# A change to a kernel

A Trainium2 kernel in raw Bass. Each change is traced through the code before it is run; then its result is given, and at the end why.

## The inputs

From the reference program:

~~~python
kernel_name = 'mk_cond_resid_d2_seqx_r2_a05498'
_drawn_inputs = setup_inputs
def setup_inputs(seed: int=0):
    np.random.seed(seed)
    _w = jnp.asarray
    def _rec_inputs():
        import jax
        import jax.numpy as jnp
        _rk = jax.random.key(seed)
        x = -0.000125 + 0.9999 * jax.random.normal(jax.random.fold_in(_rk, 1), (32, 128, 512), jnp.float32)
        _lenS = 128 - jax.random.randint(jax.random.fold_in(_rk, 7), (32,), 0, max(1, 128 // 4) + 1, jnp.int32)
        _lenS2 = 128 - jax.random.randint(jax.random.fold_in(_rk, 8), (32,), 0, max(1, 128 // 4) + 1, jnp.int32)
        cond_1024 = -0.00493535 + 1.00056 * jax.random.normal(jax.random.fold_in(_rk, 11), (32, 512), jnp.float32)
        return (x, cond_1024)
    x, cond_1024 = _rec_inputs()
    def _L0_cond_setup():
        import jax, jax.numpy as jnp
        import numpy as np
        N, T, D, H = (64, 256, 512, 512)
        key = jax.random.key(seed)
        k1, k2, k3, k4 = jax.random.split(key, 4)
        x = jax.random.normal(k1, (N, T, D), dtype=jnp.float32)
        h0 = jax.random.normal(k2, (N, H), dtype=jnp.float32)
        Wx = jax.random.normal(k3, (D, H), dtype=jnp.float32) / np.sqrt(D)
        Wh = jax.random.normal(k4, (H, H), dtype=jnp.float32) / np.sqrt(H)
        b = jnp.zeros((H,), dtype=jnp.float32)
        return {'x': x, 'h0': h0, 'Wx': Wx, 'Wh': Wh, 'b': b}
    _L0_cond_all = _L0_cond_setup()
    _L0_cond_in = {k: v for k, v in _L0_cond_all.items() if k in ('Wx', 'Wh', 'b')}
    del _L0_cond_all
    def _L1_cond_setup():
        import jax, jax.numpy as jnp
        import numpy as np
        import math
        N, T, D, H = (64, 256, 512, 512)
        key = jax.random.key(seed)
        k1, k2, k3, k4 = jax.random.split(key, 4)
        x = jax.random.normal(k1, (N, T, D), dtype=jnp.float32)
        h0 = jax.random.normal(k2, (N, H), dtype=jnp.float32)
        Wx = jax.random.normal(k3, (D, 4 * H), dtype=jnp.float32) / math.sqrt(D)
        Wh = jax.random.normal(k4, (H, 4 * H), dtype=jnp.float32) / math.sqrt(H)
        b = jnp.zeros((4 * H,), dtype=jnp.float32)
        return {'x': x, 'h0': h0, 'Wx': Wx, 'Wh': Wh, 'b': b}
    _L1_cond_all = _L1_cond_setup()
    _L1_cond_in = {k: v for k, v in _L1_cond_all.items() if k in ('Wx', 'Wh', 'b')}
    del _L1_cond_all
    return {'x': x, 'cond_1024': cond_1024, 'L0_cond_Wx': _L0_cond_in['Wx'], 'L0_cond_Wh': _L0_cond_in['Wh'], 'L0_cond_b': _L0_cond_in['b'], 'L1_cond_Wx': _L1_cond_in['Wx'], 'L1_cond_Wh': _L1_cond_in['Wh'], 'L1_cond_b': _L1_cond_in['b']}
def setup_inputs(seed=0):
    import zlib
    import numpy as np
    out = dict(_drawn_inputs(seed))
    spreads = {'L0_cond_b': (0.0, 0.1), 'L1_cond_b': (0.0, 0.295)}
    factors = {}
    for name, (base, spread) in spreads.items():
        noise = np.random.default_rng([zlib.crc32(name.encode()), seed]).standard_normal(out[name].shape)
        drawn = base * np.exp(spread * noise) if base else spread * noise
        out[name] = jnp.asarray(drawn.astype(out[name].dtype))
    for name, factor in factors.items():
        out[name] = (out[name] * factor).astype(out[name].dtype)
    return out
~~~

## The kernel

This version passes the check below. Parts that the changes do not touch are left out, as marked.

~~~python
from contextlib import ExitStack
import concourse.bass as bass
from concourse import mybir
ALU = mybir.AluOpType
ACT = mybir.ActivationFunctionType
F32 = mybir.dt.float32
F16 = mybir.dt.float16
BF16 = mybir.dt.bfloat16
I32 = mybir.dt.int32
P = 128
TG = 4
DMA = 16
LAG = 7
# ... lines 14 to 17 left out
S2 = 20
G2 = S2 // TG
S3 = 120
R0 = 14
RG = R0 // TG
RS = R0 + 2
def rnn_lstm_kernel(nc, x, h0, WxR, WhR, bR, WxL, WhL, bL, out):
    B, T, D = x.shape
    H = WhR.shape[0]
    J = H // P
    G = WhL.shape[1] // H
    GH = G * H
    GU = G * P
    NG = T // TG
    assert D == H and B * J == P and TG * B == P and J == TG and GU == 512 and B == 32
    ctx = ExitStack()
    with ctx:
        def sb(name, shape, dt=F32):
            return ctx.enter_context(nc.sbuf_tensor(name, shape, dt))
        def bank(name):
            return ctx.enter_context(nc.psum_tensor(name, [P, 512], F32))
        def sem(name):
            return ctx.enter_context(nc.semaphore(name))
        whl_raw = [sb(f"whl_raw{k}", [P, GH]) for k in range(J)]
        wxl_raw = [sb(f"wxl_raw{k}", [P, GH]) for k in range(J)]
# ... lines 43 to 46 left out
        bias_l = sb("bias_l", [P, GU])
# ... lines 48 to 61 left out
        pre_l = sb("pre_l", [P, GU])
        gates = sb("gates", [P, GU])
# ... lines 64 to 76 left out
        ident = sb("ident", [P, P])
# ... lines 78 to 90 left out
        g_inverses = sb("g_inverses", [P, 6, NG])
# ... lines 92 to 95 left out
        unscale, unscale_r = g_products[:, 0, :], g_products[:, 3, :]
        g_scale, g_scale_r = g_inverses[:, 1:3, :], g_inverses[:, 4:6, :]
        OF_H, OF_X = 0, 1
        X_PEAK = 7
        R_PEAK = 8 + NG
        bias_rows_l, bias_rows_r, spread_j = pre_l[0:J, :], pre_r[0:J, :], gates[0:J, 0:P]
# ... lines 102 to 106 left out
        tw = {n: t_halves(home) for n, home in zip((1, 2, 3, 4), (whl_raw[0], whl_raw[1], whl_raw[2], wr_raw[OF_X]))}
        yA = [wr_raw[OF_H][:, i * 8 * P:(i + 1) * 8 * P].rearrange("p (a k q b) -> p a k q b", a=8, k=2, q=2) for i in range(2)]
# ... lines 109 to 120 stand in the diff
        s_bias_l = sem("bias_l_loaded")
# ... lines 122 to 149 left out
        rnn_pre = sem("rnn_preactivation")
# ... lines 151 to 171 left out
        xl_mm = sem("xl_product")
# ... lines 173 to 194 stand in the diff
        lstm_c = sem("lstm_c")
        lstm_h = sem("lstm_h")
        lstm_hT = sem("lstm_h_turned")
        lstm_hi = sem("lstm_h_high")
# ... lines 199 to 204 stand in the diff
        END = T + LAG
# ... lines 206 to 213 left out
        BATCH_AT = [SCALE_AT[OF_X], 12] + [TG * g - 6 for g, _ in BATCHES[2:BY_PRODUCT]] + [TG * g - 7 for g, _ in BATCHES[BY_PRODUCT:]]
# ... lines 215 to 225 left out
        W_HIGH_LATE_AT = {8: [(OF_X, 0)]}
# ... lines 227 to 233 stand in the diff
        Y_HALVES_AT.update({4 * g + 4: g for g in range(G1 + 1, G2)})
# ... lines 235 to 238 left out
        TURN_FIRST = range(R0, S2 + LAG - 1)
# ... lines 240 to 245 left out
        def group_scales(eng, g):
            eng.wait_ge(scale_step, X_STEPS * (batch_of(g) + 1))
        def y_turned(g):
            return yT[g if g < 3 else (g - 3) % 2]
        def pair_at(k):
# ... lines 251 to 262 stand in the diff
            return 0 if g < 4 else g // 4
# ... lines 264 to 277 left out
        def t_block(n, chunk):
            rows = wxl_raw[chunk if n in (1, 3) else 2 + chunk]
            return rows[:, 0:GH // 2] if n in (1, 4) else rows[:, GH // 2:GH]
        raw = [whl_raw, wxl_raw]
        split = [whl, wxl]
        def wait(eng, s, value):
            if value > 0:
                eng.wait_ge(s, value)
# ... lines 286 to 295 stand in the diff
        def sliced_dram(t, first):
# ... lines 297 to 304 left out
        def input_product_done(eng, s):
            if s == 0:
                eng.wait_ge(lstm_mm, 1)
            elif s > 0:
                eng.wait_ge(xl_mm, s)
        def x_loaded(eng, g):
            eng.wait_ge(x_in[g % NX], DMA * J * (g // NX + 1))
        def store_last(eng, j):
            done = stored if j < 2 else stored_by_act
            eng.dma_start(sliced_dram(out, T - TG)[j][:, TG - 1, :], xb[(NG - 1) % NX][quarter(j), TG - 1, :]).then_inc(done, DMA)
        block = ctx.enter_context(nc.Block())
        def load_x(eng, g):
            for j, src in enumerate(sliced_dram(x, g * TG)):
                eng.dma_start(xb[g % NX][quarter(j), :, :], src).then_inc(x_in[g % NX], DMA)
        @block.sync
        def _(sp):
# ... lines 321 to 372 left out
        def _(pool):
# ... lines 374 to 379 left out
            def add_out(s):
# ... lines 381 to 384 left out
                nc.gpsimd.tensor_tensor(xb[g % NX][:, t, :], xb[g % NX][:, t, :], h_l[s % 2][:, :], ALU.add).then_inc(out_done, 1)
            def add_y(r):
                g, t = group(r)
                if t == 0:
                    x_loaded(pool, g)
                    pool.wait_ge(x_turned, g + 1)
                    wait(pool, x_peaked, g + 1 - G1)
                pool.wait_ge(rnn_h, r + 1)
                nc.gpsimd.tensor_tensor(xb[g % NX][:, t, :], xb[g % NX][:, t, :], h_r[r % 2][:, :], ALU.add).then_inc(y_done, 1)
            def add_bias_r16(r):
                pool.wait_ge(r16_out, r - R0 + 1)
                nc.gpsimd.tensor_tensor(xr[r % 2][:, :], xr[r % 2][:, :], bias_r, ALU.add).then_inc(r16_sum, 1)
            def t_piece(i):
# ... lines 398 to 401 left out
                if i % 8 == 0:
                    wait(pool, t_made, i)
                top, bottom = wxl_raw[chunk], wxl_raw[2 + chunk]
                left, right = slice(cols, cols + HALF), slice(GH // 2 + cols, GH // 2 + cols + HALF)
# ... lines 406 to 408 left out
                             4: (bottom[:, left], bottom[:, left], bottom[:, right])}[n]
# ... lines 410 to 417 stand in the diff
            def y_in_blocks(s):
                done = 4 * ((s - S2) // 2)
                pool.wait_ge(yT_done, s + 2)
                y_block(s, 4, 0, 1, ALU.add)
                y_block(s, 6, 2, 0, ALU.subtract)
                pool.wait_ge(y_blocks, done + 1)
# ... lines 424 to 435 stand in the diff
                    if t == 0:
                        pool.wait_ge(x_turned, g + 1)
                        if g < G2 + 2:
                            pool.wait_ge(r_split, 6)
                            pool.wait_ge(rnn_mm, R0)
# ... lines 441 to 444 left out
                    nc.gpsimd.tensor_tensor(yA[g % 2][:, first:first + 2, :, t // 2, :],
                                            xT[g % 2][:, :, t, :].rearrange("p (a k) b -> p a k b", a=2),
                                            hT_r[:, :, :].rearrange("p (a k) b -> p a k b", a=2), ALU.add).then_inc(yT_done, 1)
                    return
                if t == 0:
                    pool.wait_ge(x_turned, g + 1)
                    if g == 2:
                        pool.wait_ge(lstm_mm, N0)
# ... lines 453 to 459 left out
                        pool.wait_ge(y_split, g - 1 - G1)
# ... lines 461 to 466 stand in the diff
                    add_bias_r16(k)
                for i in T_MADE_AT.get(k, []):
# ... lines 469 to 477 stand in the diff
                    add_y(k)
        @block.scalar
        def _(act):
# ... lines 481 to 485 left out
            nc.scalar.activation(table_first[:, :], ones[:, 0:1], ACT.Sigmoid)
            act.wait_ge(bias_mm, 1)
            nc.scalar.activation(bias_r, ps_l[2][:, 0:P], ACT.Copy).then_inc(bias_done, 1)
            def bias_of_l():
                act.wait_ge(bias_mm, 2)
                nc.scalar.activation(bias_l[:, :], ps_l[1][:, :], ACT.Copy).then_inc(bias_done, 1)
            def seed_step_0():
                act.wait_ge(bias_done, 2)
                act.wait_ge(banks_written, 1)
                nc.scalar.activation(ps_l[0][:, :], bias_l[:, :], ACT.Copy).then_inc(l0_seeded, 1)
            def x16_hi(g):
# ... lines 497 to 500 left out
                nc.scalar.activation(x16[0][g % 2][:, :, :], xT[g % 2][:, :, :, :].rearrange("p k t b -> p k (t b)"), ACT.Copy,
                                     scale=g_scale_r[:, OF_X, g:g + 1]).then_inc(x16_high, 1)
            def y_scale(g):
# ... lines 504 to 507 left out
                nc.scalar.activation(y, y, ACT.Copy, scale=m_scale[:, :]).then_inc(y_scaled, 1)
            def y_hi(g):
                act.wait_ge(yT_done, TG * (g + 1))
                group_scales(act, g)
                if g == G1:
                    act.wait_ge(lstm_mm, N0)
# ... lines 514 to 516 left out
                nc.scalar.activation(in_halves(y16[0][g % 2], g), in_f32(g), ACT.Copy,
                                     scale=g_scale[:, OF_X, g:g + 1]).then_inc(y_high, 1)
            def y_pair_hi(s):
                g, t = group(s)
                act.wait_ge(yT_done, s + 2)
                act.wait_ge(y_blocks, 4 * ((s - S2) // 2 + 1))
                group_scales(act, g)
                act.wait_ge(t_split, 4)
                wait(act, pair_mm, (s - S2) // 2 - 3)
                nc.scalar.activation(y_pair(yS[0][g % 2], t), y_pair_f32(g, t), ACT.Copy,
                                     scale=g_scale[:, OF_X, g:g + 1]).then_inc(y_high, 1)
            def t_block_high(n, chunk):
                act.wait_ge(t_made, 8 * T_ORDER.index(n) + 4 * (chunk + 1))
                act.wait_ge(y_split, y_splits(TG * 2))
                if n == 4:
                    act.wait_ge(r_split, 6)
# ... lines 533 to 569 stand in the diff
                                     accum_out=peaks[:, J * of + k:J * of + k + 1]).then_inc(w_peaked[of], 1)
            def peak_by_act(g):
# ... lines 572 to 574 left out
                else:
                    act.wait_ge(w_split[OF_H], J)
                    act.wait_ge(lstm_mm, N0)
                    scratch = whl_raw[1][:, (g - 3) * HALF:(g - 2) * HALF].bitcast(BF16)
# ... lines 579 to 584 left out
            def weight_high(of, k):
                act.wait_ge(w_step[of], W_STEPS)
                nc.scalar.activation(split[of][0][k][:, :], raw[of][k][:, :], ACT.Copy,
                                     scale=w_scale[:, of:of + 1]).then_inc(w_high[of], 1)
            def rnn_weight_high(of):
                act.wait_ge(r_step, R_STEPS)
                for dst, src in r_parts(wr[of][0], wr_raw[of]):
                    nc.scalar.activation(dst, src, ACT.Copy, scale=r_scale[:, of:of + 1]).then_inc(r_high[of], 1)
            def other_half_out(r):
# ... lines 594 to 597 left out
                nc.scalar.activation(xr[r % 2][64:128, :], ps_r[r % 2][0:64, P:2 * P], ACT.Copy,
                                     scale=unscale_r[0:64, g:g + 1]).then_inc(r16_out, 1)
# ... lines 600 to 604 left out
            def seed_r(r):
# ... lines 606 to 610 left out
                nc.scalar.activation(ps_r[r % 2][:, 0:2 * P], bias_r_0[:, :], ACT.Copy,
                                     scale=g_inverses[:, 3, g:g + 1]).then_inc(r_seeded, 1)
            def rnn_h_hi(r):
# ... lines 614 to 617 left out
                nc.scalar.activation(hT_r_hi[:, :, :], hT_r[:, :, :], ACT.Copy, scale=g_scale_r[:, OF_H, g:g + 1]).then_inc(rnn_hi, 1)
            def seed_l(s):
                g, _ = group(s)
# ... lines 621 to 623 left out
                sums_taken(act, s - 4)
                if s >= S1:
                    group_scales(act, g)
                nc.scalar.activation(ps_l[s % 4][:, :], bias_l[:, :], ACT.Copy,
                                     scale=m_scale[:, :] if s < S1 else g_inverses[:, 0, g:g + 1]).then_inc(l_seeded, 1)
            def gates_from_psum(s):
                act.wait_ge(lstm_mm, s + 1)
                wait(act, lstm_h, s)
                sums = ps_l[s % 4]
# ... lines 633 to 644 stand in the diff
            def rnn_tanh(r):
                if r < R0:
                    act.wait_ge(rnn_mm, r + 1)
                else:
                    act.wait_ge(rnn_pre, r + 1 - R0)
                wait(act, y_done, r - 1)
                nc.scalar.activation(h_r[r % 2][:, :], ps_r[r % 2][:, 0:P] if r < R0 else pre_r[:, :], ACT.Tanh).then_inc(rnn_h, 1)
# ... lines 652 to 668 stand in the diff
                        seed_l(k - LAG + 2)
# ... lines 670 to 675 left out
                    if k in R_HIGH_AT:
# ... lines 677 to 683 stand in the diff
                if k in Y_HALVES_AT:
                    y_hi(Y_HALVES_AT[k])
                if k < T:
                    rnn_tanh(k)
                if k + 2 < R0:
# ... lines 689 to 691 left out
                if k == 1:
# ... lines 693 to 704 stand in the diff
                    rnn_h_hi(k)
# ... lines 706 to 720 left out
            act.wait_ge(out_done, T)
# ... lines 722 to 724 left out
        def _(dve):
# ... lines 726 to 755 left out
            def y_pair_lo(s):
                g, t = group(s)
                dve.wait_ge(y_high, y_splits(s))
                nc.vector.scalar_tensor_tensor(out=y_pair(yS[1][g % 2], t), in0=y_pair_f32(g, t), scalar=g_scale[:, OF_X, g:g + 1],
                                               in1=y_pair(yS[0][g % 2], t), op0=ALU.mult, op1=ALU.subtract).then_inc(y_split, 1)
# ... lines 761 to 824 left out
            def x_power(i):
                (first, count), done = BATCHES[i], scale_step
                cols = slice(first, first + count)
                if i < BY_PRODUCT:
                    dve.wait_ge(peaks_all, exchange_x(i) + 1)
                    at = P + J if i == 0 else P
# ... lines 831 to 844 left out
            def x_products(i):
# ... lines 846 to 851 left out
                nc.vector.tensor_tensor(g_products[:, :, cols], g_power[:, cols].unsqueeze(1).broadcast_to(shape),
                                        factors[:, :].unsqueeze(2).broadcast_to(shape), ALU.mult).then_inc(scale_step, 1)
            def x_inverses(i):
# ... lines 855 to 857 left out
                nc.vector.reciprocal(g_inverses[:, :, cols], g_products[:, :, cols]).then_inc(scale_step, 1)
# ... lines 859 to 862 left out
            def rnn_weight_low(of):
                dve.wait_ge(r_high[of], 3)
                for (dst, src), (high, _) in zip(r_parts(wr[of][1], wr_raw[of]), r_parts(wr[of][0], wr_raw[of])):
                    nc.vector.scalar_tensor_tensor(out=dst, in0=src, scalar=r_scale[:, of:of + 1],
                                                   in1=high, op0=ALU.mult, op1=ALU.subtract).then_inc(r_split, 1)
            def weight_low(of, k):
                dve.wait_ge(w_high[of], k + 1)
                nc.vector.scalar_tensor_tensor(out=split[of][1][k][:, :], in0=raw[of][k][:, :], scalar=w_scale[:, of:of + 1],
                                               in1=split[of][0][k][:, :], op0=ALU.mult, op1=ALU.subtract).then_inc(w_split[of], 1)
            def t_block_low(n, chunk):
# ... lines 873 to 898 stand in the diff
                wait(dve, lstm_c, s)
                nc.vector.tensor_tensor(fc[:, :], gates[:, P:2 * P], c[:, :], ALU.mult).then_inc(lstm_fc, 1)
                dve.wait_ge(lstm_act, 4 * s + 2)
                nc.vector.tensor_tensor(ig[:, :], gates[:, 0:P], gates[:, 3 * P:GU], ALU.mult).then_inc(lstm_fc, 1)
                dve.wait_ge(lstm_fc, 2 * s + 2)
                nc.vector.tensor_tensor(c[:, :], fc[:, :], ig[:, :], ALU.add).then_inc(lstm_c, 1)
            def hidden(s):
                n, m = s + 1, s + 2 - N0
                dve.wait_ge(lstm_act, 4 * s + 4)
                if N0 <= n < T:
# ... lines 909 to 911 left out
                    wait(dve, lstm_hT_hi, m - 1)
                    nc.vector.scalar_tensor_tensor(out=h_hi[:, :], in0=gates[:, 2 * P:3 * P], scalar=factor, in1=tanh_c[:, :],
                                                   op0=ALU.mult, op1=ALU.mult).then_inc(lstm_hi, 1)
                    dve.wait_ge(lstm_hi, m)
                    dve.wait_ge(lstm_mm, n)
                    nc.vector.transpose(hT_hi[:, :, :], by_chunk(h_hi[:, :])).then_inc(lstm_hT_hi, 1)
                wait(dve, out_done, s - 1)
                if n == T:
                    dve.wait_ge(y_done, T)
                nc.vector.tensor_tensor(h_l[s % 2][:, :], gates[:, 2 * P:3 * P], tanh_c[:, :], ALU.mult).then_inc(lstm_h, 1)
# ... lines 922 to 959 left out
            for k in range(END):
# ... lines 961 to 987 left out
                for n_t, chunk in T_LOW_AT.get(k, []):
# ... lines 989 to 994 stand in the diff
                    rnn_weight_low(R_LOW_AT[k])
                if LAG <= k and k in TURN_X_AT:
                    turn_x(TURN_X_AT[k])
                for g in PEAK_AT.get(k, []):
# ... lines 999 to 1005 stand in the diff
                if k == ROW_SCALE_AT:
# ... lines 1007 to 1012 stand in the diff
                    rnn_weight_scale()
# ... lines 1014 to 1029 left out
        def _(pe):
# ... lines 1031 to 1078 left out
            def recurrent_halves(s):
# ... lines 1080 to 1093 left out
                parts_of(1, (1, 0)).then_inc(lstm_mm, 1)
            def product_l(s):
# ... lines 1096 to 1110 left out
                for y_part, w_part in ((0, 0), (0, 1), (1, 0)):
                    for k in range(J):
                        for j in range(J):
                            last = nc.tensor.matmul(ps_l[s % 4][quarter(j), :], y16[y_part][g % 2][:, k, t * B:(t + 1) * B],
                                                    gate_slice(wxl[w_part][k], j), start=False, stop=False, skip_group_check=True)
                last.then_inc(xl_mm, 1)
            def block_product(p, n, parts, done=None):
# ... lines 1118 to 1124 stand in the diff
                        weights = wxl[w_part][k][:, 0:GH // 2]
                    elif n == 2:
                        weights = wxl[w_part][2 + k][:, 0:GH // 2]
                    elif n == 3:
                        weights = wxl[w_part][2 + k][:, GH // 2:GH]
                    else:
                        weights = tw[{4: 4, 5: 1, 6: 2, 7: 3}[n]][w_part][:, k, :]
                    weights = weights.rearrange("p (g j u) -> p j g u", g=2, j=J)
                    for j in range(J):
                        last = nc.tensor.matmul(at[quarter(j), :], stationary, weights[:, j, :, :], start=False,
                                                stop=(y_part == 1 and k == 1), skip_group_check=True)
# ... lines 1136 to 1168 stand in the diff
                if r == 0:
# ... lines 1170 to 1172 left out
                wait(pe, r_seeded, r - 1)
                for k in range(J):
                    for j in range(J):
                        last = nc.tensor.matmul(ps_r[r % 2][quarter(j), 0:P], xT[g % 2][:, k, t, :],
# ... lines 1177 to 1229 left out
            def spread_peaks(exchange, n):
# ... lines 1231 to 1233 left out
                nc.tensor.matmul(ps_pk[:, P:P + n], ones[0:n, :], peak_diag[0:n, 0:n], start=True, stop=True).then_inc(peaks_all, 1)
            def next_product_r(r):
                if r < R0:
                    product_r(r)
                elif r < T:
                    product_r16(r)
            def fill(to, n):
                halves = ident[:, :].bitcast(F16)
                for _ in range(n):
                    last = nc.tensor.matmul(to[:, :], halves[:, 0:P], halves.unsqueeze(1).broadcast_to([P, 2, 2 * P]), start=True,
                                            stop=True)
# ... lines 1245 to 1251 stand in the diff
            for r in (0, 1):
                nc.tensor.matmul(ps_r[r][:, 0:P], spread_j, bias_rows_r, start=True, stop=True)
            pe.wait_ge(s_bias_l, DMA)
            nc.tensor.matmul(ps_l[1][:, :], spread_j, bias_rows_l, start=True, stop=True).then_inc(bias_mm, 1)
            pe.wait_ge(bias_done, 1)
            fill(ps_l[2], 6).then_inc(banks_written, 1)
            product_r(0)
            for k in range(END):
                if 1 <= k - LAG < S3:
                    recurrent_l(k - LAG)
                elif S3 <= k - LAG:
                    recurrent_halves(k - LAG)
# ... lines 1264 to 1270 stand in the diff
                    fill(ps_pk, 2)
# ... lines 1272 to 1312 left out
                if N0 <= k - LAG + 2 < S1:
# ... lines 1314 to 1323 stand in the diff
                    recurrent_r(k)
                if R0 <= k < T:
# ... lines 1326 to 1335 stand in the diff
def kernel(**inputs):
# ... lines 1337 to 1350 left out
~~~

## The check

Each version is built for the chip and then run in the instruction-level simulator with its race detector on. The run must end, and the outputs must be finite and agree with the reference within bounds. A version can fail by a data race, a semaphore race, a deadlock, NaN or inf, wrong values, a read of memory that it has not written, or a refusal by the build. The simulator fills memory that was never written with NaN and refuses most reads of bytes that still belong to an earlier tile.

## Change 1, to the kernel above

~~~diff
--- before.py
+++ after.py
@@ -109,12 +109,11 @@
         yS = [[wxl_raw[0][:, (2 * part + i) * 448:(2 * part + i + 1) * 448].bitcast(F16) for i in range(2)] for part in (0, 1)]
         peak_row, peak_largest, peak_wide = wxl_raw[2][0:1, 0:4 * P], wxl_raw[2][0:1, 4 * P:4 * P + 4], wxl_raw[3][:, 0:4]
         HALF = 2 * P
-        zeros, bias_diff, u2 = [wxl_raw[1][:, i * HALF:(i + 1) * HALF] for i in range(3)]
-        in_21 = [wxl_raw[1][:, (3 + i) * HALF:(4 + i) * HALF] for i in range(2)]
-        in_22 = [wxl_raw[1][:, (5 + i) * HALF:(6 + i) * HALF] for i in range(2)]
+        bias_diff, m5_wide = [wxl_raw[1][:, i * HALF:(i + 1) * HALF] for i in range(2)]
         ps_l = [bank(f"ps_l{i}") for i in range(4)]
         ps_pk = bank("ps_pk")
         ps_r = [bank("ps_r0"), bank("ps_r1")]
+        ps_end = bank("ps_end")
         s_h0 = sem("h0_loaded")
         s_wr = [sem("whr_loaded"), sem("wxr_loaded")]
         s_bias_r = sem("bias_r_loaded")
@@ -173,22 +172,22 @@
         t_made = sem("t_blocks")
         t_high = sem("t_blocks_high")
         t_split = sem("t_blocks_split")
-        const_done = sem("zeros_and_bias_difference")
+        const_done = sem("bias_difference")
         y_blocks = sem("y_blocks")
-        a_zeroed = sem("first_bank_zeroed")
-        b_biased = sem("second_bank_biased")
+        a_seeded = sem("first_quarter_seeded")
+        d_seeded = sem("last_quarter_seeded")
         m1_mm = sem("m1_product")
         m5_mm = sem("m5_product")
         m6_mm = sem("m6_product")
+        m7_mm = sem("m7_product")
         m1_copied = sem("m1_copied")
-        m7_copied = sem("m7_copied")
-        u2_out = sem("u2_out")
-        u4_out = sem("u4_out")
-        in_21_done = sem("u2_with_bias")
+        m5_out = sem("m5_out")
+        u2_copied = sem("u2_copied")
+        b_sum = sem("u4_in_place")
+        d_sum = sem("last_quarter_in_place")
         pair_mm = sem("pair_products")
         lstm_mm = sem("lstm_product")
         lstm_if_mm = sem("lstm_product_of_i_and_f")
-        lstm_pre = sem("lstm_preactivation")
         l_seeded = sem("lstm_bias_in_place")
         lstm_act = sem("lstm_activation")
         lstm_fc = sem("lstm_products_of_c")
@@ -199,6 +198,7 @@
         lstm_lo = sem("lstm_h_low")
         lstm_hT_hi = sem("lstm_hT_high")
         lstm_hT_lo = sem("lstm_hT_low")
+        r_bank_written = sem("first_rnn_bank_written")
         out_done = sem("out_step")
         stored = sem("out_stored")
         stored_by_act = sem("out_stored_by_scalar")
@@ -227,7 +227,7 @@
         R_HIGH_AT = {5: OF_X, 11: OF_H}
         X16_AT = {12: RG}
         X16_AT.update({4 * g - 2: g for g in range(RG + 1, NG)})
-        LAST_PRODUCTS = 9
+        LAST_PRODUCTS = 8
         STEP_0_AT = {2: [0], 3: [1], 4: [2], 5: [3]}
         Y_SCALE_AT = {6: 0, 7: 1}
         Y_HALVES_AT = {11: G1}
@@ -251,12 +251,14 @@
             s = k - LAG + 3
             return (s - S2) // 2 if S2 <= s < T and s % 2 == 0 else None
         IN_PAIRS = S2 + LAG - 1
+        LAST_PAIR = (T - S2) // 2 - 1
         def pair_step(p):
             return S2 + 2 * p
         def gates_psum(s, half):
             if s < S3:
                 return ps_l[s % 4][:, half * HALF:(half + 1) * HALF]
-            return ps_l[(s - S2) // 2 % 2 * 2 + half][:, s % 2 * HALF:(s % 2 + 1) * HALF]
+            banks = [ps_l[0:2], ps_l[2:4], ps_l[0:2], [ps_end, ps_r[0]]][(s - S3) // 2]
+            return banks[half][:, s % 2 * HALF:(s % 2 + 1) * HALF]
         def y_splits(s):
             return s // TG - G1 + 1 if s < S2 else G2 - G1 + (s - S2) // 2 + 1
         def batch_of(g):
@@ -286,10 +288,8 @@
         def group(step):
             return step // TG, step % TG
         def sums_taken(eng, s):
-            if 0 <= s < S2:
+            if s >= 0:
                 eng.wait_ge(lstm_act, 4 * s + 3)
-            elif s >= S2:
-                eng.wait_ge(lstm_pre, 2 * (s - S2 + 1))
         def unscale_l(s):
             g, _ = group(s)
             return 1.0 if s < N0 else m_unscale[:, :] if s < S1 else unscale[:, g:g + 1]
@@ -410,8 +410,7 @@
                 nc.gpsimd.tensor_tensor(dst, a, b, ALU.subtract).then_inc(t_made, 1)
             def constants():
                 pool.wait_ge(t_split, 4)
-                nc.gpsimd.memset(zeros, 0.0).then_inc(const_done, 1)
-                nc.gpsimd.tensor_tensor(bias_diff, bias_l[:, 0:HALF], bias_l[:, HALF:GU], ALU.subtract).then_inc(const_done, 1)
+                nc.gpsimd.tensor_tensor(bias_diff, bias_l[:, HALF:GU], bias_l[:, 0:HALF], ALU.subtract).then_inc(const_done, 1)
             def y_block(s, out, a, b, op):
                 y = yA[s // TG % 2][:, :, :, s % TG // 2, :]
                 nc.gpsimd.tensor_tensor(y[:, out, :, :], y[:, a, :, :], y[:, b, :, :], op).then_inc(y_blocks, 1)
@@ -424,12 +423,6 @@
                 y_block(s, 5, 4, 2, ALU.subtract)
                 pool.wait_ge(y_blocks, done + 3)
                 y_block(s, 7, 3, 5, ALU.subtract)
-            def add_in_21(p):
-                pool.wait_ge(const_done, 2)
-                pool.wait_ge(u2_out, p + 1)
-                if p >= 2:
-                    sums_taken(pool, pair_step(p) - 3)
-                nc.gpsimd.tensor_tensor(in_21[p % 2], u2, bias_diff, ALU.add).then_inc(in_21_done, 1)
             def add_yT(r):
                 g, t = group(r)
                 if g >= G2:
@@ -461,6 +454,8 @@
                 pool.wait_ge(rnn_hT, r + 2)
                 nc.gpsimd.tensor_tensor(y_turned(g)[:, :, t, :], xT[g % 2][:, :, t, :], hT_r[:, :, :], ALU.add).then_inc(yT_done, 1)
             for k in range(END):
+                if k == T:
+                    y_in_blocks(T - 2)
                 if 0 <= k - LAG < T - 1:
                     add_out(k - LAG)
                 if R0 <= k < RS:
@@ -469,9 +464,7 @@
                     t_piece(i)
                 if k == CONST_AT:
                     constants()
-                if pair_at(k - 1) is not None:
-                    add_in_21(pair_at(k - 1))
-                if S2 <= k - 2 < T and k % 2 == 0:
+                if S2 <= k - 2 < T - 2 and k % 2 == 0:
                     y_in_blocks(k - 2)
                 if k < T:
                     add_yT(k)
@@ -533,37 +526,38 @@
                     act.wait_ge(x_mm, R0)
                 nc.scalar.activation(tw[n][0][:, chunk, :], t_block(n, chunk), ACT.Copy,
                                      scale=w_scale[:, OF_X:OF_X + 1]).then_inc(t_high, 1)
-            def zero_first(p):
+            def seed_a(p):
                 s = pair_step(p)
-                act.wait_ge(const_done, 2)
-                sums_taken(act, s - 3)
-                nc.scalar.activation(gates_psum(s, 0), zeros, ACT.Copy).then_inc(a_zeroed, 1)
-            def bias_second(p):
+                g, _ = group(s)
+                if p < LAST_PAIR:
+                    sums_taken(act, s - 4 if s < S3 + 4 else s - 3)
+                else:
+                    act.wait_ge(r_bank_written, 1)
+                group_scales(act, g)
+                nc.scalar.activation(gates_psum(s, 0), bias_l[:, 0:HALF], ACT.Copy,
+                                     scale=g_inverses[:, 0, g:g + 1]).then_inc(a_seeded, 1)
+            def seed_d(p):
                 s = pair_step(p)
-                sums_taken(act, s - 3)
                 g, _ = group(s)
-                nc.scalar.activation(gates_psum(s + 1, 1), bias_l[:, HALF:GU], ACT.Copy,
-                                     scale=g_inverses[:, 0, g:g + 1]).then_inc(b_biased, 1)
+                act.wait_ge(const_done, 1)
+                if p < LAST_PAIR:
+                    sums_taken(act, s - 3)
+                nc.scalar.activation(gates_psum(s + 1, 1), bias_diff, ACT.Copy,
+                                     scale=g_inverses[:, 0, g:g + 1]).then_inc(d_seeded, 1)
             def copy_m1(p):
                 s = pair_step(p)
                 act.wait_ge(m1_mm, p + 1)
+                if S3 <= s < S3 + 4:
+                    act.wait_ge(m5_mm, p + 1)
                 nc.scalar.activation(gates_psum(s, 1), gates_psum(s, 0), ACT.Copy).then_inc(m1_copied, 1)
-            def copy_m7(p):
+            def take_m5(p):
+                act.wait_ge(m5_mm, p + 1)
+                wait(act, d_sum, p)
+                nc.scalar.activation(m5_wide, gates_psum(pair_step(p) + 1, 1), ACT.Copy).then_inc(m5_out, 1)
+            def copy_u2(p):
                 s = pair_step(p)
-                act.wait_ge(m5_mm, p + 1)
-                nc.scalar.activation(gates_psum(s + 1, 0), gates_psum(s + 1, 1), ACT.Copy).then_inc(m7_copied, 1)
-            def take_u2(p):
-                s = pair_step(p)
-                g, _ = group(s)
                 act.wait_ge(m6_mm, p + 1)
-                wait(act, in_21_done, p)
-                nc.scalar.activation(u2, gates_psum(s, 1), ACT.Copy, scale=unscale[:, g:g + 1]).then_inc(u2_out, 1)
-            def take_u4(p):
-                s = pair_step(p)
-                g, _ = group(s)
-                act.wait_ge(m5_mm, p + 1)
-                sums_taken(act, s - 3)
-                nc.scalar.activation(in_22[p % 2], gates_psum(s, 1), ACT.Copy, scale=unscale[:, g:g + 1]).then_inc(u4_out, 1)
+                nc.scalar.activation(gates_psum(s + 1, 0), gates_psum(s, 1), ACT.Copy).then_inc(u2_copied, 1)
             def weight_bound(of, k):
                 act.wait_ge((s_whl, s_wxl)[of][k], DMA)
                 nc.scalar.activation(split[of][1][k][:, :].bitcast(BF16), raw[of][k][:, :], ACT.Abs,
@@ -633,12 +627,14 @@
                 nc.scalar.activation(gates[:, 0:2 * P], sums[:, 0:2 * P], ACT.Sigmoid, scale=unscale_l(s)).then_inc(lstm_act, 1)
                 nc.scalar.activation(gates[:, 3 * P:GU], sums[:, 3 * P:GU], ACT.Tanh, scale=unscale_l(s)).then_inc(lstm_act, 1)
                 nc.scalar.activation(gates[:, 2 * P:3 * P], sums[:, 2 * P:3 * P], ACT.Sigmoid, scale=unscale_l(s)).then_inc(lstm_act, 1)
-            def gate_values(s):
-                act.wait_ge(lstm_pre, 2 * (s - S2) + 1)
-                nc.scalar.activation(gates[:, 0:2 * P], pre_l[:, 0:2 * P], ACT.Sigmoid).then_inc(lstm_act, 1)
-                act.wait_ge(lstm_pre, 2 * (s - S2) + 2)
-                nc.scalar.activation(gates[:, 3 * P:GU], pre_l[:, 3 * P:GU], ACT.Tanh).then_inc(lstm_act, 1)
-                nc.scalar.activation(gates[:, 2 * P:3 * P], pre_l[:, 2 * P:3 * P], ACT.Sigmoid).then_inc(lstm_act, 1)
+            def gates_from_halves(s):
+                act.wait_ge(lstm_h, s)
+                act.wait_ge(lstm_if_mm, s - S3 + 1)
+                nc.scalar.activation(gates[:, 0:2 * P], gates_psum(s, 0), ACT.Sigmoid, scale=unscale_l(s)).then_inc(lstm_act, 1)
+                act.wait_ge(lstm_mm, s + 1)
+                sums = gates_psum(s, 1)
+                nc.scalar.activation(gates[:, 3 * P:GU], sums[:, P:2 * P], ACT.Tanh, scale=unscale_l(s)).then_inc(lstm_act, 1)
+                nc.scalar.activation(gates[:, 2 * P:3 * P], sums[:, 0:P], ACT.Sigmoid, scale=unscale_l(s)).then_inc(lstm_act, 1)
             def cell_tanh(s):
                 act.wait_ge(lstm_c, s + 1)
                 nc.scalar.activation(tanh_c[:, :], c[:, :], ACT.Tanh).then_inc(lstm_act, 1)
@@ -652,17 +648,32 @@
             for k in range(END):
                 n, t = k // TG, k % TG
                 if 0 <= k - LAG:
-                    if k - LAG < S2:
+                    if k - LAG < S3:
                         gates_from_psum(k - LAG)
                     else:
-                        gate_values(k - LAG)
-                    if pair_at(k) is not None:
-                        zero_first(pair_at(k))
-                    if pair_at(k - 1) is not None and k - LAG + 2 < S3:
-                        take_u2(pair_at(k - 1))
+                        gates_from_halves(k - LAG)
+                    if k < T and pair_at(k) is not None:
+                        seed_d(pair_at(k))
+                    if k < T and pair_at(k - 1) is not None:
+                        copy_u2(pair_at(k - 1))
+                    if k == T:
+                        seed_a(LAST_PAIR - 1)
+                    if k == T + 1:
+                        copy_u2(LAST_PAIR - 1)
                     cell_tanh(k - LAG)
-                    if pair_at(k - 1) is not None and k - LAG + 2 >= S3:
-                        take_u2(pair_at(k - 1))
+                    if k == T:
+                        seed_d(LAST_PAIR - 1)
+                        seed_a(LAST_PAIR)
+                        seed_d(LAST_PAIR)
+                        y_pair_hi(T - 2)
+                        copy_m1(LAST_PAIR - 1)
+                    if k == T + 1:
+                        take_m5(LAST_PAIR - 1)
+                        copy_m1(LAST_PAIR)
+                    if k == T + 3:
+                        take_m5(LAST_PAIR)
+                    if k == T + 2:
+                        copy_u2(LAST_PAIR)
                     if k - LAG + 3 < S1:
                         seed_l(k - LAG + 3)
                     if S1 <= k - LAG + 2 < S2:
@@ -677,7 +688,7 @@
                         rnn_weight_high(R_HIGH_AT[k])
                 if k in X16_AT:
                     x16_hi(X16_AT[k])
-                if S2 <= k - 3 < T and k % 2:
+                if S2 <= k - 3 < T - 2 and k % 2:
                     y_pair_hi(k - 3)
                 if R0 <= k < T:
                     other_half_out(k)
@@ -693,12 +704,11 @@
                     seed_step_0()
                 for g in PEAK_ON_ACT_AT.get(k, []):
                     peak_by_act(g)
-                if pair_at(k) is not None:
-                    bias_second(pair_at(k))
+                if k < T and pair_at(k) is not None:
                     copy_m1(pair_at(k))
-                if pair_at(k - 1) is not None:
-                    copy_m7(pair_at(k - 1))
-                    take_u4(pair_at(k - 1))
+                    take_m5(pair_at(k))
+                if k + 1 < T and pair_at(k + 1) is not None:
+                    seed_a(pair_at(k + 1))
                 if RS <= k + 2 < T:
                     seed_r(k + 2)
                 if R0 - 1 <= k < T - 1:
@@ -873,26 +883,17 @@
                 dve.wait_ge(t_high, 2 * T_ORDER.index(n) + chunk + 1)
                 nc.vector.scalar_tensor_tensor(out=tw[n][1][:, chunk, :], in0=t_block(n, chunk), scalar=w_scale[:, OF_X:OF_X + 1],
                                                in1=tw[n][0][:, chunk, :], op0=ALU.mult, op1=ALU.subtract).then_inc(t_split, 1)
-            def sums_with_bias(s):
-                if s < S3:
-                    dve.wait_ge(lstm_mm, s + 1)
-                else:
-                    dve.wait_ge(lstm_if_mm, s - S3 + 1)
-                added = [bias_l[:, 0:HALF], bias_l[:, HALF:GU]]
-                if s % 2:
-                    p = (s - S2) // 2
-                    added = [in_21[p % 2], in_22[p % 2]]
-                    dve.wait_ge(in_21_done, p + 1)
-                    dve.wait_ge(u4_out, p + 1)
-                for half in (0, 1):
-                    if half == 1 and s >= S3:
-                        dve.wait_ge(lstm_mm, s + 1)
-                    nc.vector.scalar_tensor_tensor(out=pre_l[:, half * HALF:(half + 1) * HALF], in0=gates_psum(s, half),
-                                                   scalar=unscale_l(s),
-                                                   in1=added[half], op0=ALU.mult, op1=ALU.add).then_inc(lstm_pre, 1)
+            def add_m5(p):
+                s = pair_step(p)
+                dve.wait_ge(m5_out, p + 1)
+                dve.wait_ge(u2_copied, p + 1)
+                nc.vector.tensor_tensor(gates_psum(s, 1), gates_psum(s, 1), m5_wide, ALU.add).then_inc(b_sum, 1)
+            def add_u3(p):
+                s = pair_step(p)
+                dve.wait_ge(m5_out, p + 1)
+                dve.wait_ge(m7_mm, p + 1)
+                nc.vector.tensor_tensor(gates_psum(s + 1, 1), gates_psum(s + 1, 0), m5_wide, ALU.add).then_inc(d_sum, 1)
             def cell(s):
-                if s >= S2:
-                    sums_with_bias(s)
                 dve.wait_ge(lstm_act, 4 * s + 1)
                 if s == 0:
                     dve.wait_ge(c_zero, 1)
@@ -989,6 +990,8 @@
                     t_block_low(n_t, chunk)
                 if R0 <= k < T:
                     rnn_add_r16(k)
+                if k < T and pair_at(k - 1) is not None:
+                    add_m5(pair_at(k - 1))
                 if k in TURN_FIRST:
                     rnn_turn(k)
                 if k in R_LOW_AT:
@@ -999,7 +1002,7 @@
                     peak_of_x(g)
                 if k in Y_HALVES_AT:
                     y_lo(Y_HALVES_AT[k])
-                if S2 <= k - 3 < T and k % 2:
+                if S2 <= k - 3 < T - 2 and k % 2:
                     y_pair_lo(k - 3)
                 if k in X16_AT:
                     x16_lo(X16_AT[k])
@@ -1007,6 +1010,16 @@
                     weight_scale(OF_X)
                 if LAG <= k < T and k not in TURN_FIRST:
                     rnn_turn(k)
+                if k < T and pair_at(k - 1) is not None:
+                    add_u3(pair_at(k - 1))
+                if k == T:
+                    y_pair_lo(T - 2)
+                if k == T + 1:
+                    add_m5(LAST_PAIR - 1)
+                    add_u3(LAST_PAIR - 1)
+                if k == T + 3:
+                    add_m5(LAST_PAIR)
+                    add_u3(LAST_PAIR)
                 for of, chunk in W_LOW_LATE_AT.get(k, []):
                     weight_low(of, chunk)
                 if k == R_STEPS_AT:
@@ -1118,7 +1131,7 @@
                 s = pair_step(p)
                 g, t = group(s)
                 block = {1: 1, 2: 2, 3: 6, 4: 0, 5: 3, 6: 4, 7: 5}[n]
-                at = gates_psum(*{1: (s, 0), 2: (s, 0), 3: (s, 1), 5: (s, 1), 6: (s, 1), 4: (s + 1, 0), 7: (s + 1, 1)}[n])
+                at = gates_psum(*{1: (s, 0), 2: (s, 0), 3: (s, 1), 5: (s + 1, 1), 6: (s, 1), 4: (s + 1, 0), 7: (s + 1, 0)}[n])
                 for y_part, w_part, k in parts:
                     stationary = yS[y_part][g % 2].rearrange("p (a k q b) -> p a k q b", a=7, k=2, q=2)[:, block, k, t // 2, :]
                     if n == 1:
@@ -1136,33 +1149,38 @@
                 if done is not None:
                     last.then_inc(done, 1)
             ALL = [(0, 0, 0), (0, 0, 1), (0, 1, 0), (0, 1, 1), (1, 0, 0), (1, 0, 1)]
-            def pair_first(p):
+            def pair_m1(p):
                 s = pair_step(p)
                 pe.wait_ge(y_split, y_splits(s))
-                pe.wait_ge(a_zeroed, p + 1)
+                pe.wait_ge(a_seeded, p + 1)
                 block_product(p, 1, ALL, m1_mm)
-            def pair_second(p):
+            def pair_m5(p):
+                if p == 0:
+                    pe.wait_ge(t_split, 2)
+                pe.wait_ge(d_seeded, p + 1)
+                if p >= LAST_PAIR - 1:
+                    pe.wait_ge(u2_copied, p + 1)
+                block_product(p, 5, ALL, m5_mm)
+            def pair_m6(p, m2_parts):
                 if p == 0:
                     pe.wait_ge(t_split, 6)
-                pe.wait_ge(b_biased, p + 1)
                 pe.wait_ge(m1_copied, p + 1)
-                block_product(p, 7, ALL)
+                block_product(p, 2, m2_parts)
                 block_product(p, 6, ALL, m6_mm)
-            def pair_third(p):
+            def pair_m7(p):
+                pe.wait_ge(u2_copied, p + 1)
+                block_product(p, 7, ALL, m7_mm)
+            def pair_m3(p, m2_parts):
                 if pair_step(p) < S3:
-                    pe.wait_ge(u2_out, p + 1)
-                    block_product(p, 2, ALL[:3])
+                    pe.wait_ge(b_sum, p + 1)
                 else:
-                    block_product(p, 2, ALL[:3])
-                    pe.wait_ge(u2_out, p + 1)
-                block_product(p, 5, ALL, m5_mm)
-            def pair_last(p):
-                pe.wait_ge(m7_copied, p + 1)
-                pe.wait_ge(u4_out, p + 1)
+                    pe.wait_ge(d_sum, p + 1)
+                block_product(p, 2, m2_parts)
                 block_product(p, 3, ALL)
-                block_product(p, 2, ALL[3:])
+            def pair_m4(p):
                 if p == 0:
                     pe.wait_ge(t_split, 8)
+                pe.wait_ge(d_sum, p + 1)
                 block_product(p, 4, ALL, pair_mm)
             def product_r(r):
                 g, t = group(r)
@@ -1245,7 +1263,8 @@
                 return last
             pe.wait_ge(ident_done, 1)
             fill(ps_l[3], 3)
-            fill(ps_l[0], 3)
+            fill(ps_l[0], 2)
+            fill(ps_end, 1)
             pe.wait_ge(spread_j_done, 1)
             pe.wait_ge(s_bias_r, DMA)
             nc.tensor.matmul(ps_l[2][:, 0:P], spread_j, bias_rows_r, start=True, stop=True).then_inc(bias_mm, 1)
@@ -1264,7 +1283,7 @@
                 if k == END - 2:
                     pe.wait_ge(scale_step, X_STEPS * BY_PRODUCT)
                     for _ in range(LAST_PRODUCTS):
-                        nc.tensor.matmul(ps_pk[:, 0:P], ident[:, :], ident[:, :], start=True, stop=True)
+                        nc.tensor.matmul(ps_l[0][:, 0:P], ident[:, :], ident[:, :], start=True, stop=True)
                 if k == LAG - 1:
                     step_0_input(0)
                 if k == 0:
@@ -1314,10 +1333,14 @@
                     product_l(k - LAG + 2)
                 if S1 <= k - LAG + 1 < S2:
                     product_l(k - LAG + 1)
-                if pair_at(k - 2) is not None:
-                    pair_last(pair_at(k - 2))
-                if pair_at(k - 1) is not None:
-                    pair_second(pair_at(k - 1))
+                if k <= T and pair_at(k - 2) is not None:
+                    pair_m3(pair_at(k - 2), ALL[3:])
+                    if pair_step(pair_at(k - 2)) >= S3:
+                        pair_m4(pair_at(k - 2))
+                if k < T and pair_at(k - 1) is not None:
+                    pair_m6(pair_at(k - 1), ALL[:3])
+                if pair_at(k - 3) is not None and pair_step(pair_at(k - 3)) < S3:
+                    pair_m4(pair_at(k - 3))
                 if k >= IN_PAIRS:
                     next_product_r(k + 1)
                 if LAG < k < R0:
@@ -1326,10 +1349,30 @@
                     recurrent_r16(k)
                 if LAG <= k < IN_PAIRS:
                     next_product_r(k + 1)
-                if pair_at(k - 1) is not None:
-                    pair_third(pair_at(k - 1))
-                if pair_at(k) is not None:
-                    pair_first(pair_at(k))
+                if k < T and pair_at(k - 1) is not None:
+                    pair_m7(pair_at(k - 1))
+                if k < T and pair_at(k) is not None:
+                    pair_m1(pair_at(k))
+                    pair_m5(pair_at(k))
+                if k == T:
+                    pe.wait_ge(rnn_pre, T - R0 - 1)
+                    fill(ps_r[0], 1).then_inc(r_bank_written, 1)
+                    pair_m1(LAST_PAIR - 1)
+                if k == T + 1:
+                    pair_m6(LAST_PAIR - 1, [])
+                    pair_m1(LAST_PAIR)
+                    pair_m5(LAST_PAIR - 1)
+                    pair_m7(LAST_PAIR - 1)
+                if k == T + 2:
+                    pair_m3(LAST_PAIR - 1, ALL)
+                    pair_m4(LAST_PAIR - 1)
+                    pair_m6(LAST_PAIR, [])
+                if k == T + 3:
+                    pair_m5(LAST_PAIR)
+                    pair_m7(LAST_PAIR)
+                if k == T + 4:
+                    pair_m3(LAST_PAIR, ALL)
+                    pair_m4(LAST_PAIR)
                 if k == SCALE_AT[OF_X]:
                     spread_peaks(EXCHANGE[OF_X], J + BATCHES[0][1])
 _INS = ["x", "cond_1024", "L0_cond_Wx", "L0_cond_Wh", "L0_cond_b", "L1_cond_Wx", "L1_cond_Wh", "L1_cond_b"]
~~~

### Trace

1. The diff in order.
 - Buffers: `zeros`, `u2`, `in_21`, `in_22` go; `bias_diff`, `m5_wide` take columns 0:256 and 256:512 of `wxl_raw[1]`. Bank `ps_end` is added.
 - Semaphores: seven removed (`lstm_pre` among them), eight added (`r_bank_written` among them).
 - `gates_psum`: steps 126/127 move to `[ps_end, ps_r[0]]`. `sums_taken` always uses `lstm_act`.
 - Pool: one constant, no `add_in_21`, `y_in_blocks(126)` first at k=128.
 - Scalar: `seed_a`, `seed_d`, `copy_m1`, `take_m5`, `copy_u2`, `gates_from_halves`.
 - Vector: `add_m5`, `add_u3` replace `sums_with_bias`.
 - PE: M5 and M7 change place, the pair is resplit, there is a tail schedule, and the last fillers target `ps_l[0]`.

2. Space. Banks are 4 `ps_l`, `ps_pk`, 2 `ps_r` and `ps_end`, 8 of 8. SBUF has no new tensor.

3. Algebra. (s,0) is seeded with b0 and becomes M1+b0. Its copy plus M6 gives (s,1)=U2+b0, which is copied to (s+1,0). M5 lands on `bias_diff` = b1-b0. `add_m5` gives (s,1)=U2+M5+b1, then M3. M7 makes (s+1,0)=U3+b0; `add_u3` gives (s+1,1)=U3+M5+b1; then M4 finishes (s+1,0). Are M4 and M2 kept out of what is copied? M2 waits `m1_copied`, M4 waits `d_sum`. Every half gets its own bias once. Both seeds use `g_inverses[:, 0, g]`, and the gates use `unscale[:, g]`; a pair lies in one group. The numbers agree.

4. Pair times. `pair_at(k)` gives s=k-4, so p=0 (s=20) is at k=24, p=51 (s=122) at k=126, p=52 and 53 at 128 and 130. Those two are handled by the tail code.

5. Steady pair s=20, banks A=0, B=1.
 - `seed_a(0)` at k=23 waits for step 16, whose gates ran in the same iteration. `seed_d(0)` at k=24 waits for step 17, bank 1, likewise.
 - PE M1 (bank 0), then M5 (bank 1) while `copy_m1` works in bank 0. `take_m5` reads bank 1 after `m5_mm`.
 - k=25: M2 first half and M6 in bank 0 after `m1_copied`. `copy_u2` reads bank 0 and writes bank 1. M7 waits `u2_copied`.
 - `add_m5` uses bank 0 while M7 uses bank 1. M3 waits `b_sum`, M4 waits `d_sum`.
 Could PE enter bank 1 while `take_m5` reads? Only M7 is next there, behind `u2_copied`, a later increment on the strict-FIFO Scalar queue. No collision.

6. Pair s=120, halves layout: M1 bank 0, M5 in bank 1, and `copy_m1` writes bank 1. That would collide, but `act.wait_ge(m5_mm, p + 1)` under `S3 <= s < S3 + 4` holds it. M7 then works in bank 0 while `add_m5` is in bank 1. M3 and the second half of M2 wait `d_sum`, after both Vector additions. M4 runs at k=126, before step 120 at k=127. Pair 51 repeats this on banks 2 and 3, its M3 and M4 running at k=128.

7. `m5_wide` reuse. `take_m5(p)` waits `d_sum` >= p, so `add_u3(p-1)`, and the earlier `add_m5(p-1)` on that engine, are finished. Its first write follows `const_done`, itself after `t_split` 4. Does any T block still need `wxl_raw[1]`? Only the blocks of n=1 and 3 lie in rows 0 and 1. `T_ORDER` is not printed, but T1 needs the half that T3 replaces and T2 replaces the half T3 needs, which fits 1,3,2,4 and the waits 2, 6, 8. `d_seeded` demands 4 in any case.

8. Vector operands: each addition has one PSUM input and one SBUF input, with fp32 output to PSUM. That respects the one-PSUM-tensor limit stated in the Trainium skill (PSUM page).

9. Tail, k=128. Scalar: gates of 121, `seed_a(52)` into bank 0 after `lstm_act` 487, tanh, `seed_d(52)` bank 1, then `seed_a(53)` waiting for `r_bank_written`. PE: step 121, M3/M4 of pair 51 (`d_sum` 52, from Vector k=127), wait `rnn_pre` >= 113, fill, M1(52). Is 113 right? r=126 gives 126+1-14=113, the last user of `ps_r[0]`. Its Scalar copy precedes that sum through `r16_out`. `copy_m1(52)` gets `m1_mm` 53. `y_pair_hi(126)` needs `pair_mm` 50, which M4(49) supplies at k=125, and `y_blocks` 216, supplied by the Pool at k=128 from `yT_done` 128.

10. k=129: PE M6(52), M1(53), M5(52) after `u2_copied` 53, M7(52). Scalar `copy_u2(52)` waits `m6_mm` 53, which is ahead of M5 on PE; then `take_m5(52)`, `copy_m1(53)`. An empty list leaves `last` unset in `block_product(p, 2, [])`, but `done` is None there. k=130: M3, M4 of 52, M6(53) after `m1_copied` 54. k=131: M5(53), M7(53) after `u2_copied` 54 from k=130. k=132: M3, M4 of 53. Steps 124 and 126 start at 131 and 133. Every wait points backwards or to an instruction issued independently of it; no cycle shows.

11. Written bits. Matmuls with start=False add onto Scalar-written seeds only where bits are set. `fill(ps_end, 1)` covers 512 columns at the start. `ps_r[0]` may have bits only in its first 256 columns; the k=128 fill covers all 512 before `seed_d(53)` and `copy_m1(53)`. `ps_l[0]` keeps its two fills. Accumulation is sound.

12. `gates_from_halves(s)`: `lstm_h` >= s frees `gates`; `lstm_if_mm` then `lstm_mm` order the reads. Scalar reads bank 0 while PE does the g/o half in bank 1; the split is in unprinted lines, as the count already implied. The removed `pre_l` hand-off left only waits subsumed by `lstm_act`.

13. Last fillers overwrite `ps_l[0]` at k=133. Is step 125 read by then? They follow `recurrent_halves(126)`, which needs h of step 125 and so its gates. Its waits are in unprinted lines, but the data dependence requires them.

14. Weighing. No fault found. The riskiest new access is the takeover of `ps_r[0]`, closed by `pe.wait_ge(rnn_pre, T - R0 - 1)` and `r_bank_written`; next comes `copy_m1` in the shared bank at s=120, closed by `m5_mm`. What remains is risk in unprinted lines. The version is forecast to pass.

Verdict before the run: it passes the check (chance of passing: 83 in 100).

### Result

The version failed with a data race.

~~~text
PsumBankConflict: PSUM bank conflict (core 0): PE WRITE(ps_l1) and the earlier Activation READ(ps_l1) both use PSUM bank 1, partitions 0-31, and nothing orders them: the earlier instruction is Activation instruction #1455 and engine PE is only synchronized with Activation instructions through #1454.
Prior Instruction I-5596 : ACT Activation wait:S[last_quarter_in_place]>=50 out=[dt.float32@wxl_raw1_set+256:[[2048, 128], [1, 256]]] in=[dt.float32@ps_l1_set+256:[[512, 128], [1, 256]], 0, 1, 0] func=ActivationFunctionType.Copy  update:S[m5_out]++1
Current Instruction I-31775 :  PE Matmult out=[dt.float32@ps_l1_set:[[512, 32], [1, 256]]] in=[dt.float16@whl_raw1_set:[[4096, 128], [512, 2], [1, 128]], dt.float16@wxl_raw0_set+512:[[4096, 128], [1, 32]]] start_tensor_calc=False stop_tensor_calc=False tile_size=(128, 32) tile_position=(0, 0) 
~~~

## Trying a fix

The message sets Activation #1455 against a PE write to columns 0:256 of `ps_l1`. The read is `take_m5(50)`: it waits `last_quarter_in_place` >= 50 and reads columns 256:512. The write's weights come from `whl_raw1`, home of `tw[2]`, so it is M6(50). At s=120 `gates_psum` puts (120,1) and (121,1) in bank 1, unlike the steady layout. The new order issues M5 before M6, but `pair_m6` waits only for `m1_copied` >= 51, the increment of `copy_m1`, Activation #1454. `take_m5` follows it unawaited. Pair 51 has the same gap in bank 3. PE needs `m5_out` >= p+1 before M6 for these two pairs. Pairs 52 and 53 issue M6 before M5, so a wait there would deadlock; earlier pairs keep M6 in another bank.

~~~diff
--- before.py
+++ after.py
@@ -1167,4 +1167,6 @@
                 pe.wait_ge(m1_copied, p + 1)
                 block_product(p, 2, m2_parts)
+                if S3 <= pair_step(p) < S3 + 4:
+                    pe.wait_ge(m5_out, p + 1)
                 block_product(p, 6, ALL, m6_mm)
             def pair_m7(p):
~~~

M6 of pairs 50 and 51 now starts after the shared-bank read. `take_m5(p)` needs M5(p), issued earlier on PE, and `d_sum` >= p, whose M7(p-1) also precedes; no cycle forms. The next `m5_out` increment needs `d_sum` of this pair, hence M6, so it follows the wait. No space is added. The remaining risk is a hidden fault in the tail, mainly around `ps_r[0]` and left-out waits of `recurrent_halves`, but passing is more likely. Chance of passing: 77 in 100.

The patched version passed the check.

The run confirms that the wait on `m5_out` removes the race and that no second fault hid behind it in the simulator; the patched version was not run on a chip. The patch cures the fault. For pairs 50 and 51 it takes away the overlap of M6 with `take_m5`, which was the fault; the first half of M2 works in the other bank and may still run beside the read. Issuing `take_m5` before `copy_m1` for these two pairs would let `m1_copied` cover the read.

## Why change 1 failed

The deciding rule, from the message and the Trainium skill's PSUM page, goes by bank and 32-partition quadrant, so disjoint columns do not help. On a chip an overlap raises `PSUM_COLLISION` and mostly corrupts the reader's data.

In the passing kernel M7 and M6 ran back to back after `m1_copied`, and M5 waited for `u2_out`; the later read of M5's result held PE through `u4_out`.

The trace in hindsight. Step 6 went wrong. It followed M1, M5 and `copy_m1` in the halves layout, saw that "`copy_m1` writes bank 1", and then said "M7 then works in bank 0", leaving out M6. Step 5's answer, "Only M7 is next there", holds for s=20, where M6's `gates_psum(s, 1)` lies in bank 0. It was carried over unchecked to s=120, where `banks[half]` moves that output into the bank `take_m5` reads.

The printed code showed it: `copy_m1(pair_at(k))` is followed at once by `take_m5(pair_at(k))`. Step 6's "Pair 51 repeats this" repeated the omission on banks 2 and 3. Step 14 then ranked the `m5_mm` guard as closing the shared bank, though it orders only M5 before the copy.

Step 7's order of the T blocks was an inference, and the `d_seeded` wait does not replace it: a count of 4 in `t_split` shows the blocks in `wxl_raw[1]` split only if T1 and T3 come first. The passing kernel already wrote the same columns after the same wait, so the change adds no hazard there.

Step 11 miscounts in saying that "`ps_l[0]` keeps its two fills": the diff cuts them from three to two. One fill covers all 512 columns, so its conclusion does not depend on the count.

To carry over. When a change puts PSUM halves in a different bank layout for some steps, redo the list of every matmul and every Scalar or Vector access per bank for that layout, and check that the waits order every two accesses, reads or writes, that different engines make to the same bank and quadrant. A PE wait must cover the last such access before the matmul, and not merely the instruction before it.
